# A change to a kernel

A Trainium2 kernel in Tile. Each change is traced through the code before it is run; then its result is given, and at the end why.

## The inputs

The reference program's inputs, by name, type and shape:

~~~text
x: float32 [64, 256, 320]
ctx_2048: float32 [64, 77, 512]
fside_S_0: float32 [256]
L0_xattn_Wq: float32 [320, 320]
L0_xattn_Wk: float32 [320, 512]
L0_xattn_Wv: float32 [320, 512]
L0_xattn_Wk_ip: float32 [320, 512]
L0_xattn_Wv_ip: float32 [320, 512]
L0_xattn_Wo: float32 [320, 320]
L0_xattn_bo: float32 [320]
L1_xattn_W_q: float32 [320, 320]
L1_xattn_W_k: float32 [512, 320]
L1_xattn_W_v: float32 [512, 320]
L1_xattn_W_k_ip: float32 [512, 320]
L1_xattn_W_v_ip: float32 [512, 320]
L1_xattn_W_out: float32 [320, 320]
L1_xattn_b_out: float32 [320]
~~~

## The kernel

This version passes the check below.

~~~python
from contextlib import ExitStack
import concourse.bass as bass
import concourse.tile as tile
from concourse import mybir
from concourse.masks import make_identity
from concourse._compat import with_exitstack
F32 = mybir.dt.float32
AF = mybir.ActivationFunctionType
ALU = mybir.AluOpType
AX = mybir.AxisListType
PSUM = bass.MemoryType.PSUM
H = 20
D = 16
C = 320
E = 512
S = 256
T = 77
NIP = 4
TT = T - NIP
P = 128
KE = E // P
PAD = 32
CP = H * PAD
CH = ((0, 128), (128, 128), (256, 64))
HALF = 64
CK = C + HALF
UNITS = ((0, 0), (0, 1), (1, 0), (1, 1), (2, 0))
SCALE = D**-0.5
SEM = 0.5
EPS = 1e-12
@with_exitstack
def tile_two_cross_attentions(ctx: ExitStack, tc: tile.TileContext, a: dict, out: bass.AP):
    nc = tc.nc
    x_in, c_in, cip_in = a["x"], a["ctx"], a["ctx_ip"]
    NB = x_in.shape[1] // S
    NP = NB // 2
    S2 = 2 * S
    const = ctx.enter_context(tc.tile_pool(name="const", bufs=1))
    big = ctx.enter_context(tc.tile_pool(name="big", bufs=2))
    xp = ctx.enter_context(tc.tile_pool(name="xp", bufs=3))
    ptp = ctx.enter_context(tc.tile_pool(name="ptp", bufs=6))
    sp = ctx.enter_context(tc.tile_pool(name="sp", bufs=4))
    small = ctx.enter_context(tc.tile_pool(name="small", bufs=4))
    psc = ctx.enter_context(tc.tile_pool(name="psc", bufs=2, space=PSUM))
    ptr = ctx.enter_context(tc.tile_pool(name="ptr", bufs=2, space=PSUM))
    pms = ctx.enter_context(tc.tile_pool(name="pms", bufs=2, space=PSUM))
    def load_chan(name):
        w = const.tile([P, 3, C], F32, tag=name, name=name)
        for i, (c0, n) in enumerate(CH):
            nc.sync.dma_start(w[:n, i, :], a[name][c0 : c0 + n, :])
        return w
    def load_ctx_weight(name, into=None):
        w = const.tile([P, KE, C], F32, tag=name, name=name) if into is None else into
        nc.sync.dma_start(w, a[name].rearrange("(k p) c -> p k c", p=P))
        return w
    def load_key_weight(name, into=None):
        w = const.tile([P, KE, CK], F32, tag=name, name=name) if into is None else into
        rows = a[name].rearrange("(k p) c -> p k c", p=P)
        nc.sync.dma_start(w[:, :, :C], rows)
        nc.sync.dma_start(w[:, :, C:], rows[:, :, C - HALF :])
        return w
    def load_out(name):
        w = const.tile([P, 3, C], F32, tag=name, name=name)
        for h in range(H):
            r = h % 8 * D
            nc.sync.dma_start(w[r : r + D, h // 8, :], a[name][h * PAD : h * PAD + D, :])
        return w
    def load_bias(name):
        w = const.tile([P, 3], F32, tag=name, name=name)
        for i, (c0, n) in enumerate(CH):
            nc.sync.dma_start(w[:n, i : i + 1], a[name][c0 : c0 + n, :])
        return w
    def load_pair(p):
        ct = big.tile([P, KE, 2, T], F32, tag="ct", name=f"ct{p}", bufs=3)
        nc.sync.dma_start(
            ct.rearrange("p k b t -> p k (b t)"),
            c_in[:, 2 * p * T : 2 * (p + 1) * T].rearrange("(k p) t -> p k t", p=P),
        )
        xt = xp.tile([P, 3, S2], F32, tag="x", name=f"x{p}")
        for i, (c0, n) in enumerate(CH):
            nc.sync.dma_start(xt[:n, i, :], x_in[c0 : c0 + n, p * S2 : (p + 1) * S2])
        return ct, xt
    wk, wv, wq, wo, bo = [None] * 2, [None] * 2, [None] * 2, [None] * 2, [None] * 2
    wk[0] = load_key_weight("wk0")
    loaded = {0: load_pair(0)}
    wq[0], wv[0] = load_chan("wq0"), load_ctx_weight("wv0")
    wo[0], bo[0] = load_out("wo0"), load_bias("bo0")
    stage = big.tile([P, 5 * S2], F32, tag="aT", name="stage")
    wkip = stage[:, : KE * CK].rearrange("p (k c) -> p k c", c=CK)
    cip = stage[:, KE * CK : KE * (CK + NIP * NB)].rearrange("p (k t) -> p k t", k=KE)
    load_key_weight("wkip1", wkip)
    nc.sync.dma_start(cip, cip_in.rearrange("(k p) t -> p k t", p=P))
    wk[1], wq[1], wv[1] = load_key_weight("wk1"), load_chan("wq1"), load_ctx_weight("wv1")
    wvip = load_ctx_weight("wvip1")
    wo[1], bo[1] = load_out("wo1"), load_bias("bo1")
    smask = const.tile([P, 2], F32, tag="smask", name="smask")
    nc.sync.dma_start(smask, a["smask"])
    ident = const.tile([P, P], F32, tag="ident", name="ident")
    make_identity(nc, ident)
    ones = const.tile([P, P], F32, tag="ones", name="ones")
    nc.vector.memset(ones, 1.0)
    def blocks(name, rows, n, width):
        m = const.tile([P, n], F32, tag=name, name=name)
        nc.gpsimd.memset(m, 1.0)
        nc.gpsimd.affine_select(
            out=m[:rows], in_=m[:rows], pattern=[[-width, n]], compare_op=ALU.is_ge,
            fill=0.0, base=0, channel_multiplier=1,
        )
        nc.gpsimd.affine_select(
            out=m[:rows], in_=m[:rows], pattern=[[width, n]], compare_op=ALU.is_ge,
            fill=0.0, base=width - 1, channel_multiplier=-1,
        )
        return m
    head_mask = blocks("head_mask", P, 8, D)
    nc.gpsimd.tensor_add(head_mask[:, :4], head_mask[:, :4], head_mask[:, 4:])
    ip_mask = blocks("ip_mask", H * NIP, H, NIP)
    vpad = [
        [const.tile([T, H // 2, 3, D], F32, tag=f"v{i}{b}", name=f"v{i}{b}") for b in range(2)] for i in range(2)
    ]
    vip_bd = [const.tile([H * NIP, C], F32, tag=f"vip{b}", name=f"vip{b}") for b in range(2)]
    for t in (*vpad[0], *vpad[1]):
        nc.vector.memset(t, 0.0)
    kipT = const.tile([P, 3, NIP * NB], F32, tag="kipT", name="kipT")
    rip = const.tile([P, NIP * NB], F32, tag="rip", name="rip")
    def image_tokens():
        for i in range(3):
            ps = pms.tile([P, 512], F32, tag="ms", name=f"kip_ps{i}")
            for k in range(KE):
                nc.tensor.matmul(
                    ps[:, : NIP * NB], wkip[:, k, i * P : (i + 1) * P], cip[:, k, :],
                    start=(k == 0), stop=(k == KE - 1),
                )
            nc.scalar.copy(kipT[:, i, :], ps[:, : NIP * NB])
        sq = big.tile([P, KE, NIP * NB], F32, tag="aT", name="cip_sq")
        nc.vector.tensor_mul(sq, cip, cip)
        ps = pms.tile([P, 512], F32, tag="ms", name="ss_ps")
        for k in range(KE):
            nc.tensor.matmul(ps[:, : NIP * NB], ones, sq[:, k, :], start=(k == 0), stop=(k == KE - 1))
        nc.vector.tensor_scalar_max(rip, ps[:, : NIP * NB], EPS * EPS)
        nc.scalar.activation(rip, rip, AF.Sqrt)
        nc.vector.reciprocal(rip, rip)
    def keys(l, p, ct):
        nt = (T, TT)[l]
        kT = big.tile([P, 3, 2, T], F32, tag=f"kT{l}", name=f"kT{l}_{p}")
        for i in range(3):
            ps = pms.tile([P, 512], F32, tag="ms", name=f"k_ps{l}_{p}_{i}")
            pv = ps[:, : 2 * nt].rearrange("p (b t) -> p b t", b=2)
            for k in range(KE):
                nc.tensor.matmul(
                    pv, wk[l][:, k, i * P : (i + 1) * P], ct[:, k, :, :nt],
                    start=(k == 0), stop=(k == KE - 1),
                )
            nc.scalar.copy(kT[:, i, :, :nt], pv)
        if l:
            nc.gpsimd.tensor_copy(
                kT[:, :, :, nt:],
                kipT[:, :, 2 * p * NIP : 2 * (p + 1) * NIP].rearrange("p i (b t) -> p i b t", b=2),
            )
        return kT
    def keys_by_head(l, p, b, kT):
        kbd = big.tile([P, 3, 4, T], F32, tag="kbd", name=f"kbd{l}_{p}_{b}", bufs=4)
        full = [P, 3, 4, T]
        nc.gpsimd.tensor_tensor(
            kbd,
            kT[:, :, b, :].unsqueeze(2).broadcast_to(full),
            head_mask[:, :4].unsqueeze(1).unsqueeze(3).broadcast_to(full),
            ALU.mult,
        )
        return kbd
    def values(l, p, b, ct):
        nt = (T, TT)[l]
        ps = pms.tile([P, 512], F32, tag="ms", name=f"v_ps{l}_{p}_{b}")
        for k in range(KE):
            nc.tensor.matmul(ps[:nt, :C], ct[:, k, b, :nt], wv[l][:, k, :], start=(k == 0), stop=(k == KE - 1))
        for e in range(2):
            nc.scalar.copy(
                vpad[l][b][:nt, :, 2 * e, :], ps[:nt, :C].rearrange("p (j e d) -> p j e d", e=2, d=D)[:, :, e, :]
            )
    def image_values(p, b, ct):
        n = H * NIP
        rep = small.tile([P, KE, H, NIP], F32, tag="rep", name=f"rep{p}_{b}", bufs=1)
        nc.gpsimd.tensor_copy(rep, ct[:, :, b, TT:].unsqueeze(2).broadcast_to([P, KE, H, NIP]))
        ps = pms.tile([P, 512], F32, tag="ms", name=f"vip_ps{p}_{b}")
        for k in range(KE):
            nc.tensor.matmul(
                ps[:n, :C], rep[:, k].rearrange("p h t -> p (h t)"), wvip[:, k, :],
                start=(k == 0), stop=(k == KE - 1),
            )
        nc.vector.tensor_mul(
            vip_bd[b].rearrange("p (h d) -> p h d", d=D),
            ps[:n, :C].rearrange("p (h d) -> p h d", d=D),
            ip_mask[:n].unsqueeze(2).broadcast_to([n, H, D]),
        )
    def gram(p, b, ct):
        ps = pms.tile([P, 512], F32, tag="ms", name=f"g_ps{p}_{b}")
        for k in range(KE):
            nc.tensor.matmul(ps[:TT, :T], ct[:, k, b, :TT], ct[:, k, b, :], start=(k == 0), stop=(k == KE - 1))
        g = small.tile([TT, T], F32, tag="gram", name=f"gram{p}_{b}", bufs=3)
        nc.vector.tensor_copy(g[:, :TT], ps[:TT, :TT])
        t0 = (2 * p + b) * NIP
        nc.vector.tensor_mul(g[:, TT:], ps[:TT, TT:T], rip[:TT, t0 : t0 + NIP])
        return g
    def queries(l, p, xt):
        qT = big.tile([P, 2, S2], F32, tag="q", name=f"q{l}_{p}")
        q2 = big.tile([P, 2, P], F32, tag="q2", name=f"q2{l}_{p}")
        for m in range(2):
            ps = pms.tile([P, 512], F32, tag="ms", name=f"q_ps{l}_{p}_{m}")
            for i, (_, kn) in enumerate(CH):
                nc.tensor.matmul(
                    ps, wq[l][:kn, i, m * P : (m + 1) * P], xt[:kn, i, :], start=(i == 0), stop=(i == 2)
                )
            nc.scalar.copy(qT[:, m, :], ps)
        ps = pms.tile([P, 512], F32, tag="ms", name=f"q_ps{l}_{p}_2")
        for i, (_, kn) in enumerate(CH):
            for s in range(2):
                nc.tensor.matmul(
                    ps[s * HALF : (s + 1) * HALF, :S].rearrange("p (b t) -> p b t", b=2),
                    wq[l][:kn, i, C - HALF :],
                    xt[:kn, i, :].rearrange("p (b s t) -> p b s t", b=2, s=2)[:, :, s, :],
                    start=(i == 0), stop=(i == 2),
                )
        nc.scalar.copy(q2.rearrange("p b t -> p (b t)"), ps[:, :S])
        return qT, q2
    def eight(t, b, u):
        part, s = UNITS[u]
        if part == 2:
            return t[:, b, :, 16:]
        return t[:, b, s, 8 * part : 8 * part + 8].rearrange("p (j g) ... -> p j g ...", j=2)
    def softmax(l, p, b, u, q, kbd, att):
        nt = (T, TT)[l]
        name = f"{l}_{p}_{b}{u}"
        part, s = UNITS[u]
        ps = psc.tile([P, 2, 512], F32, tag="sc", name=f"sc{name}")
        for j in range(2):
            r0, t0 = j * HALF, b * S + s * P
            rows = q[1][r0 : r0 + HALF, b, :] if part == 2 else q[0][r0 : r0 + HALF, part, t0 : t0 + P]
            nc.tensor.matmul(
                ps[:, j, : 4 * T], rows, kbd[r0 : r0 + HALF, part].rearrange("p g t -> p (g t)"),
                start=True, stop=True,
            )
        sc = ps[:, :, : 4 * T].rearrange("p j (g t) -> p j g t", t=T)
        mx = small.tile([P, 2, 4], F32, tag="mx", name=f"mx{name}")
        nc.vector.tensor_reduce(mx, sc[:, :, :, :nt], AX.X, ALU.max)
        w = sp.tile([P, 2, 4, T], F32, tag="w", name=f"w{name}")
        wt = w[:, :, :, :nt]
        full = [P, 2, 4, nt]
        nc.vector.tensor_tensor(wt, sc[:, :, :, :nt], mx.unsqueeze(3).broadcast_to(full), ALU.subtract)
        if l:
            nc.scalar.copy(eight(att, b, u), sc[:, :, :, nt:])
        nc.scalar.activation(wt, wt, AF.Exp, scale=SCALE)
        sm = small.tile([P, 2, 4], F32, tag="sm", name=f"sm{name}")
        nc.vector.tensor_reduce(sm, wt, AX.X, ALU.add)
        nc.vector.reciprocal(sm, sm)
        nc.gpsimd.tensor_tensor(wt, wt, sm.unsqueeze(3).broadcast_to(full), ALU.mult)
        return w
    def transposed(l, p, b, u, w, pts):
        nt = (T, TT)[l]
        part, s = UNITS[u]
        if part not in pts:
            pts[part] = ptp.tile([T, 8, S], F32, tag="pt", name=f"pt{l}_{p}_{b}_{part}")
        for j in range(2):
            ps = ptr.tile([P, 4, P], F32, tag="tr", name=f"tr{l}_{p}_{b}{u}_{j}")
            for i in range(4):
                nc.tensor.transpose(ps[:nt, i, :], w[:, j, i, :nt], ident)
            h0, at = (0, j) if part == 2 else (4 * j, s)
            nc.scalar.copy(pts[part][:nt, h0 : h0 + 4, at * P : (at + 1) * P], ps[:nt])
    def semantics(p, b, u, w, pts, g_sb, num, nrm):
        part, s = UNITS[u]
        ps = psc.tile([P, 2, 512], F32, tag="sc", name=f"sem{p}_{b}{u}")
        for j in range(2):
            for i in range(4):
                h, at = (i, j) if part == 2 else (4 * j + i, s)
                nc.tensor.matmul(
                    ps[:, j, i * T : (i + 1) * T], pts[part][:TT, h, at * P : (at + 1) * P], g_sb,
                    start=True, stop=True,
                )
        sm = ps[:, :, : 4 * T].rearrange("p j (g t) -> p j g t", t=T)
        nc.scalar.copy(eight(num, b, u), sm[:, :, :, TT:])
        prod = sp.tile([P, 2, 4, TT], F32, tag="prod", name=f"prod{p}_{b}{u}", bufs=1)
        nc.vector.tensor_tensor(prod, sm[:, :, :, :TT], w[:, :, :, :TT], ALU.mult)
        nc.vector.tensor_reduce(eight(nrm, b, u), prod, AX.X, ALU.add)
    def attend(l, p, b, part, pts, aT):
        nt, n = (T, TT)[l], CH[part][1]
        ps = pms.tile([P, 512], F32, tag="ms", name=f"pv{l}_{p}_{b}_{part}")
        for e in range(2):
            for j in range(n // PAD):
                nc.tensor.matmul(
                    ps[j * PAD : (j + 1) * PAD, :S],
                    vpad[l][b][:nt, 4 * part + j, e : e + 2, :].rearrange("p e d -> p (e d)"),
                    pts[part][:nt, 2 * j + e, :],
                    start=(e == 0), stop=(e == 1),
                )
        nc.scalar.copy(aT[:n, part, b * S : (b + 1) * S], ps[:n, :S])
    def image_weights(p, att, num, nrm):
        flat = "p b s h t -> p (b s h) t"
        r = nrm.rearrange("p b s h -> p (b s h)")
        nc.vector.tensor_scalar_max(r, r, EPS * EPS)
        nc.scalar.activation(r, r, AF.Sqrt)
        nc.vector.reciprocal(r, r)
        n3, a3 = num.rearrange(flat), att.rearrange(flat)
        full = [P, 4 * H, NIP]
        nc.vector.tensor_mul(n3, n3, r.unsqueeze(2).broadcast_to(full))
        nc.vector.scalar_tensor_tensor(n3, n3, SEM / SCALE, a3, ALU.mult, ALU.add)
        mx = small.tile([P, 4 * H], F32, tag="imx", name=f"imx{p}", bufs=2)
        nc.vector.tensor_reduce(mx, n3, AX.X, ALU.max)
        nc.vector.tensor_sub(n3, n3, mx.unsqueeze(2).broadcast_to(full))
        nc.scalar.activation(n3, n3, AF.Exp, scale=SCALE)
        nc.vector.tensor_reduce(mx, n3, AX.X, ALU.add)
        nc.vector.reciprocal(mx, mx)
        m4 = mx.rearrange("p (b s h) -> p b s h", b=2, s=2)
        nc.vector.tensor_mul(m4, m4, smask.unsqueeze(1).unsqueeze(3).broadcast_to([P, 2, 2, H]))
        nc.vector.tensor_mul(n3, n3, mx.unsqueeze(2).broadcast_to(full))
    def image_transposed(p, num):
        n = H * NIP
        ps = ptr.tile([P, 4, P], F32, tag="tr", name=f"itr{p}")
        for b in range(2):
            for s in range(2):
                nc.tensor.transpose(ps[:n, 2 * b + s, :], num[:, b, s].rearrange("p h t -> p (h t)"), ident)
        wT = big.tile([n, S2], F32, tag="iwT", name=f"iwT{p}", bufs=1)
        nc.scalar.copy(wT, ps[:n].rearrange("p j t -> p (j t)"))
        return wT
    def image_attend(p, wT, aT):
        for i, (c0, n) in enumerate(CH):
            ps = pms.tile([P, 512], F32, tag="ms", name=f"ipv{p}_{i}")
            for b in range(2):
                nc.tensor.matmul(
                    ps[:n, b * S : (b + 1) * S], vip_bd[b][:, c0 : c0 + n],
                    wT[:, b * S : (b + 1) * S], start=True, stop=True,
                )
            nc.vector.tensor_add(aT[:n, i, :], ps[:n], aT[:n, i, :])
    def project(l, p, aT, xt):
        for m, (c0, n) in enumerate(CH):
            ps = pms.tile([P, 512], F32, tag="ms", name=f"o_ps{l}_{p}_{m}")
            for k, (_, kn) in enumerate(CH):
                nc.tensor.matmul(ps[:n], wo[l][:kn, k, c0 : c0 + n], aT[:kn, k, :], start=(k == 0), stop=(k == 2))
            nc.vector.scalar_tensor_tensor(
                xt[:n, m, :], ps[:n], bo[l][:n, m : m + 1], xt[:n, m, :], ALU.add, ALU.add
            )
    def layer(l, p):
        ct, xt = loaded[p]
        kT = keys(l, p, ct)
        kbd = [keys_by_head(l, p, 0, kT), None]
        yield
        for b in range(2):
            values(l, p, b, ct)
        att = num = nrm = g_sb = None
        if l:
            for b in range(2):
                image_values(p, b, ct)
            g_sb = [gram(p, b, ct) for b in range(2)]
            att = small.tile([P, 2, 2, H, NIP], F32, tag="att", name=f"att{p}", bufs=2)
            num = small.tile([P, 2, 2, H, NIP], F32, tag="num", name=f"num{p}", bufs=2)
            nrm = small.tile([P, 2, 2, H], F32, tag="nrm", name=f"nrm{p}", bufs=2)
        yield
        q = queries(l, p, xt)
        aT = big.tile([P, 3, S2], F32, tag="aT", name=f"aT{l}_{p}")
        yield
        pts = [{}, {}]
        def after(b, u, w):
            part, s = UNITS[u]
            if l:
                semantics(p, b, u, w, pts[b], g_sb[b], num, nrm)
            if s or part == 2:
                attend(l, p, b, part, pts[b], aT)
        last = None
        for b in range(2):
            for u in range(len(UNITS)):
                w = softmax(l, p, b, u, q, kbd[b], att)
                if (b, u) == (0, 3):
                    kbd[1] = keys_by_head(l, p, 1, kT)
                if last:
                    transposed(l, p, *last, pts[last[0]])
                yield
                if last:
                    after(*last)
                last = (b, u, w)
                yield
        transposed(l, p, *last, pts[last[0]])
        yield
        after(*last)
        yield
        if l:
            image_weights(p, att, num, nrm)
            yield
            wT = image_transposed(p, num)
            yield
            image_attend(p, wT, aT)
            yield
        project(l, p, aT, xt)
        if l:
            for i, (c0, n) in enumerate(CH):
                nc.sync.dma_start(out[c0 : c0 + n, p * S2 : (p + 1) * S2], xt[:n, i, :])
            del loaded[p]
    image_tokens()
    for p in range(NP + 1):
        if p + 1 < NP:
            loaded[p + 1] = load_pair(p + 1)
        running = [layer(l, q) for l, q in ((0, p), (1, p - 1)) if 0 <= q < NP]
        while running:
            running = [g for g in running if next(g, True) is None]
def kernel(**inputs):
    import numpy as np
    import concourse.bacc as bacc
    from concourse.bass_utils import run_bass_kernel_spmd
    given = {k: np.asarray(v) for k, v in inputs.items()}
    nb = given["x"].shape[0]
    ctx_rows = given["ctx_2048"].reshape(nb * T, E)
    ip_rows = given["ctx_2048"][:, TT:, :].reshape(nb * NIP, E)
    def padded(w):
        rows = np.zeros((H, PAD, C), w.dtype)
        rows[:, :D] = w.reshape(H, D, C)
        return rows.reshape(CP, C)
    laid = {
        "x": given["x"].reshape(nb * S, C).T,
        "ctx": ctx_rows.T,
        "ctx_ip": ip_rows.T,
        "smask": given["fside_S_0"].reshape(S // P, P).T,
        "wq0": given["L0_xattn_Wq"].T,
        "wk0": given["L0_xattn_Wk"].T,
        "wv0": given["L0_xattn_Wv"].T,
        "wo0": padded(given["L0_xattn_Wo"].T),
        "bo0": given["L0_xattn_bo"].reshape(C, 1),
        "wq1": given["L1_xattn_W_q"],
        "wk1": given["L1_xattn_W_k"],
        "wv1": given["L1_xattn_W_v"],
        "wkip1": given["L1_xattn_W_k_ip"],
        "wvip1": given["L1_xattn_W_v_ip"],
        "wo1": padded(given["L1_xattn_W_out"]),
        "bo1": given["L1_xattn_b_out"].reshape(C, 1),
    }
    nc = bacc.Bacc("TRN2", target_bir_lowering=False, num_devices=1)
    arrays, aps = {}, {}
    for name, v in laid.items():
        v = np.ascontiguousarray(v)
        arrays[f"in_{name}_dram"] = v
        aps[name] = nc.dram_tensor(
            f"in_{name}_dram", v.shape, mybir.dt.from_np(v.dtype), kind="ExternalInput"
        ).ap()
    out = nc.dram_tensor("out_0_dram", (C, nb * S), F32, kind="ExternalOutput").ap()
    with tile.TileContext(nc) as tc:
        tile_two_cross_attentions(tc, aps, out)
    r = run_bass_kernel_spmd(nc, [arrays], core_ids=[0])
    got = r.results[0]["out_0_dram"]
    return np.ascontiguousarray(got.T).reshape(nb, S, C)
~~~

## The check

Each version is built for the chip and then run in the instruction-level simulator with its race detector on. The run must end, and the outputs must be finite and agree with the reference within bounds. A version can fail by a data race, a semaphore race, a deadlock, NaN or inf, wrong values, a read of memory that it has not written, or a refusal by the build. The simulator fills memory that was never written with NaN and refuses most reads of bytes that still belong to an earlier tile. Tile gives a tile its slot at its first write; tiles of one tag take their slots in the order in which the code first writes them, while other ready work may be reordered; a deadlock over slots is found when the kernel is built.

## Change 1, to the kernel above

~~~diff
--- before.py
+++ after.py
@@ -21,10 +21,13 @@
 KE = E // P
 PAD = 32
 CP = H * PAD
-CH = ((0, 128), (128, 128), (256, 64))
 HALF = 64
+CH = (0, 128, 192)
 CK = C + HALF
+GV = T + D + 1
 UNITS = ((0, 0), (0, 1), (1, 0), (1, 1), (2, 0))
+NU = 2 * len(UNITS)
+LAG = NU + 3
 SCALE = D**-0.5
 SEM = 0.5
 EPS = 1e-12
@@ -37,17 +40,24 @@
     S2 = 2 * S
     const = ctx.enter_context(tc.tile_pool(name="const", bufs=1))
     big = ctx.enter_context(tc.tile_pool(name="big", bufs=2))
-    xp = ctx.enter_context(tc.tile_pool(name="xp", bufs=3))
-    ptp = ctx.enter_context(tc.tile_pool(name="ptp", bufs=6))
-    sp = ctx.enter_context(tc.tile_pool(name="sp", bufs=4))
+    sp = ctx.enter_context(tc.tile_pool(name="sp", bufs=2))
     small = ctx.enter_context(tc.tile_pool(name="small", bufs=4))
     psc = ctx.enter_context(tc.tile_pool(name="psc", bufs=2, space=PSUM))
+    dram = ctx.enter_context(tc.tile_pool(name="dram", bufs=1, space=bass.MemoryType.DRAM))
     ptr = ctx.enter_context(tc.tile_pool(name="ptr", bufs=2, space=PSUM))
     pms = ctx.enter_context(tc.tile_pool(name="pms", bufs=2, space=PSUM))
     def load_chan(name):
         w = const.tile([P, 3, C], F32, tag=name, name=name)
-        for i, (c0, n) in enumerate(CH):
-            nc.sync.dma_start(w[:n, i, :], a[name][c0 : c0 + n, :])
+        nc.vector.memset(w[:HALF, 2, :], 0.0)
+        nc.sync.dma_start(w[:, :2, :], a[name][: 2 * P, :].rearrange("(i p) c -> p i c", p=P))
+        nc.sync.dma_start(w[HALF:, 2, :], a[name][2 * P :, :])
+        return w
+    def load_out(name):
+        w = const.tile([P, 3, C], F32, tag=name, name=name)
+        nc.vector.memset(w[:HALF, 2, :], 0.0)
+        for h in range(H):
+            r = h % 8 * D + HALF * (h >= 16)
+            nc.sync.dma_start(w[r : r + D, h // 8, :], a[name][h * PAD : h * PAD + D, :])
         return w
     def load_ctx_weight(name, into=None):
         w = const.tile([P, KE, C], F32, tag=name, name=name) if into is None else into
@@ -59,39 +69,36 @@
         nc.sync.dma_start(w[:, :, :C], rows)
         nc.sync.dma_start(w[:, :, C:], rows[:, :, C - HALF :])
         return w
-    def load_out(name):
-        w = const.tile([P, 3, C], F32, tag=name, name=name)
-        for h in range(H):
-            r = h % 8 * D
-            nc.sync.dma_start(w[r : r + D, h // 8, :], a[name][h * PAD : h * PAD + D, :])
-        return w
     def load_bias(name):
         w = const.tile([P, 3], F32, tag=name, name=name)
-        for i, (c0, n) in enumerate(CH):
-            nc.sync.dma_start(w[:n, i : i + 1], a[name][c0 : c0 + n, :])
+        for i, c0 in enumerate(CH):
+            nc.sync.dma_start(w[:, i : i + 1], a[name][c0 : c0 + P, :])
         return w
-    def load_pair(p):
-        ct = big.tile([P, KE, 2, T], F32, tag="ct", name=f"ct{p}", bufs=3)
+    cts, xts = {}, {}
+    def load_context(p):
+        ct = cts[p] = big.tile([P, KE, 2, T], F32, tag="ct", name=f"ct{p}", bufs=3)
         nc.sync.dma_start(
             ct.rearrange("p k b t -> p k (b t)"),
             c_in[:, 2 * p * T : 2 * (p + 1) * T].rearrange("(k p) t -> p k t", p=P),
         )
-        xt = xp.tile([P, 3, S2], F32, tag="x", name=f"x{p}")
-        for i, (c0, n) in enumerate(CH):
-            nc.sync.dma_start(xt[:n, i, :], x_in[c0 : c0 + n, p * S2 : (p + 1) * S2])
-        return ct, xt
+    def load_x(p):
+        xt = xts[p] = big.tile([P, 3, S2], F32, tag="x", name=f"x{p}", bufs=3)
+        for i, c0 in enumerate(CH):
+            nc.sync.dma_start(xt[:, i, :], x_in[c0 : c0 + P, p * S2 : (p + 1) * S2])
     wk, wv, wq, wo, bo = [None] * 2, [None] * 2, [None] * 2, [None] * 2, [None] * 2
     wk[0] = load_key_weight("wk0")
-    loaded = {0: load_pair(0)}
+    load_context(0)
+    load_x(0)
     wq[0], wv[0] = load_chan("wq0"), load_ctx_weight("wv0")
-    wo[0], bo[0] = load_out("wo0"), load_bias("bo0")
-    stage = big.tile([P, 5 * S2], F32, tag="aT", name="stage")
-    wkip = stage[:, : KE * CK].rearrange("p (k c) -> p k c", c=CK)
-    cip = stage[:, KE * CK : KE * (CK + NIP * NB)].rearrange("p (k t) -> p k t", k=KE)
+    wkip = big.tile([P, KE, CK], F32, tag="x", name="wkip", bufs=3)
+    wvip = big.tile([P, KE, C], F32, tag="x", name="wvip", bufs=3)
+    cip = big.tile([P, KE, NIP * NB], F32, tag="q1", name="cip")
+    wk[1], wv[1] = load_key_weight("wk1"), load_ctx_weight("wv1")
+    load_ctx_weight("wvip1", wvip)
     load_key_weight("wkip1", wkip)
     nc.sync.dma_start(cip, cip_in.rearrange("(k p) t -> p k t", p=P))
-    wk[1], wq[1], wv[1] = load_key_weight("wk1"), load_chan("wq1"), load_ctx_weight("wv1")
-    wvip = load_ctx_weight("wvip1")
+    wo[0], bo[0] = load_out("wo0"), load_bias("bo0")
+    wq[1] = load_chan("wq1")
     wo[1], bo[1] = load_out("wo1"), load_bias("bo1")
     smask = const.tile([P, 2], F32, tag="smask", name="smask")
     nc.sync.dma_start(smask, a["smask"])
@@ -114,12 +121,12 @@
     head_mask = blocks("head_mask", P, 8, D)
     nc.gpsimd.tensor_add(head_mask[:, :4], head_mask[:, :4], head_mask[:, 4:])
     ip_mask = blocks("ip_mask", H * NIP, H, NIP)
-    vpad = [
-        [const.tile([T, H // 2, 3, D], F32, tag=f"v{i}{b}", name=f"v{i}{b}") for b in range(2)] for i in range(2)
-    ]
-    vip_bd = [const.tile([H * NIP, C], F32, tag=f"vip{b}", name=f"vip{b}") for b in range(2)]
-    for t in (*vpad[0], *vpad[1]):
-        nc.vector.memset(t, 0.0)
+    vpad = [const.tile([T, H // 2, 3, D], F32, tag=f"v{b}", name=f"v{b}") for b in range(2)]
+    gv = [const.tile([TT, H, GV], F32, tag=f"gv{b}", name=f"gv{b}") for b in range(2)]
+    for b in range(2):
+        nc.vector.memset(vpad[b], 0.0)
+        nc.vector.memset(gv[b][:, :, GV - 1 :], 1.0)
+    vip_rows = dram.tile([NIP * NB, C], F32, tag="vip_rows", name="vip_rows")
     kipT = const.tile([P, 3, NIP * NB], F32, tag="kipT", name="kipT")
     rip = const.tile([P, NIP * NB], F32, tag="rip", name="rip")
     def image_tokens():
@@ -131,7 +138,17 @@
                     start=(k == 0), stop=(k == KE - 1),
                 )
             nc.scalar.copy(kipT[:, i, :], ps[:, : NIP * NB])
-        sq = big.tile([P, KE, NIP * NB], F32, tag="aT", name="cip_sq")
+        for r0 in range(0, NIP * NB, P):
+            n = min(P, NIP * NB - r0)
+            ps = pms.tile([P, 512], F32, tag="ms", name=f"vip_ps{r0}")
+            for k in range(KE):
+                nc.tensor.matmul(
+                    ps[:n, :C], cip[:, k, r0 : r0 + n], wvip[:, k, :], start=(k == 0), stop=(k == KE - 1)
+                )
+            rows = small.tile([P, C], F32, tag="num", name=f"vip_rows{r0}", bufs=2)
+            nc.scalar.copy(rows[:n], ps[:n, :C])
+            nc.sync.dma_start(vip_rows[r0 : r0 + n, :], rows[:n])
+        sq = wkip.rearrange("p k c -> p (k c)")[:, : KE * NIP * NB].rearrange("p (k t) -> p k t", k=KE)
         nc.vector.tensor_mul(sq, cip, cip)
         ps = pms.tile([P, 512], F32, tag="ms", name="ss_ps")
         for k in range(KE):
@@ -139,97 +156,120 @@
         nc.vector.tensor_scalar_max(rip, ps[:, : NIP * NB], EPS * EPS)
         nc.scalar.activation(rip, rip, AF.Sqrt)
         nc.vector.reciprocal(rip, rip)
-    def keys(l, p, ct):
+    kTs, kbds, qs, vips, aTs = {}, {}, {}, {}, {}
+    def keys(l, p, i):
         nt = (T, TT)[l]
-        kT = big.tile([P, 3, 2, T], F32, tag=f"kT{l}", name=f"kT{l}_{p}")
-        for i in range(3):
-            ps = pms.tile([P, 512], F32, tag="ms", name=f"k_ps{l}_{p}_{i}")
-            pv = ps[:, : 2 * nt].rearrange("p (b t) -> p b t", b=2)
-            for k in range(KE):
-                nc.tensor.matmul(
-                    pv, wk[l][:, k, i * P : (i + 1) * P], ct[:, k, :, :nt],
-                    start=(k == 0), stop=(k == KE - 1),
-                )
-            nc.scalar.copy(kT[:, i, :, :nt], pv)
+        if i == 0:
+            kTs[l] = big.tile([P, 3, 2, T], F32, tag=f"kT{l}", name=f"kT{l}_{p}", bufs=1)
+        kT = kTs[l]
+        ps = pms.tile([P, 512], F32, tag="ms", name=f"k_ps{l}_{p}_{i}")
+        pv = ps[:, : 2 * nt].rearrange("p (b t) -> p b t", b=2)
+        for k in range(KE):
+            nc.tensor.matmul(
+                pv, wk[l][:, k, i * P : (i + 1) * P], cts[p][:, k, :, :nt], start=(k == 0), stop=(k == KE - 1)
+            )
+        nc.scalar.copy(kT[:, i, :, :nt], pv)
+        if i < 2:
+            return
         if l:
             nc.gpsimd.tensor_copy(
                 kT[:, :, :, nt:],
                 kipT[:, :, 2 * p * NIP : 2 * (p + 1) * NIP].rearrange("p i (b t) -> p i b t", b=2),
             )
-        return kT
-    def keys_by_head(l, p, b, kT):
-        kbd = big.tile([P, 3, 4, T], F32, tag="kbd", name=f"kbd{l}_{p}_{b}", bufs=4)
+    def keys_by_head(l, p, b):
+        kbd = kbds[l, b] = big.tile([P, 3, 4, T], F32, tag=f"kbd{l}", name=f"kbd{l}_{p}_{b}")
         full = [P, 3, 4, T]
         nc.gpsimd.tensor_tensor(
             kbd,
-            kT[:, :, b, :].unsqueeze(2).broadcast_to(full),
+            kTs[l][:, :, b, :].unsqueeze(2).broadcast_to(full),
             head_mask[:, :4].unsqueeze(1).unsqueeze(3).broadcast_to(full),
             ALU.mult,
         )
-        return kbd
-    def values(l, p, b, ct):
+    def values(l, p, b):
         nt = (T, TT)[l]
         ps = pms.tile([P, 512], F32, tag="ms", name=f"v_ps{l}_{p}_{b}")
         for k in range(KE):
-            nc.tensor.matmul(ps[:nt, :C], ct[:, k, b, :nt], wv[l][:, k, :], start=(k == 0), stop=(k == KE - 1))
+            nc.tensor.matmul(
+                ps[:nt, :C], cts[p][:, k, b, :nt], wv[l][:, k, :], start=(k == 0), stop=(k == KE - 1)
+            )
+        if l:
+            nc.scalar.copy(
+                gv[b][:, :, T : T + D], ps[:nt, :C].rearrange("p (h d) -> p h d", d=D)
+            )
+            return
+        v = ps[:nt, :C].rearrange("p (j e d) -> p j e d", e=2, d=D)
         for e in range(2):
-            nc.scalar.copy(
-                vpad[l][b][:nt, :, 2 * e, :], ps[:nt, :C].rearrange("p (j e d) -> p j e d", e=2, d=D)[:, :, e, :]
-            )
-    def image_values(p, b, ct):
-        n = H * NIP
-        rep = small.tile([P, KE, H, NIP], F32, tag="rep", name=f"rep{p}_{b}", bufs=1)
-        nc.gpsimd.tensor_copy(rep, ct[:, :, b, TT:].unsqueeze(2).broadcast_to([P, KE, H, NIP]))
-        ps = pms.tile([P, 512], F32, tag="ms", name=f"vip_ps{p}_{b}")
-        for k in range(KE):
-            nc.tensor.matmul(
-                ps[:n, :C], rep[:, k].rearrange("p h t -> p (h t)"), wvip[:, k, :],
-                start=(k == 0), stop=(k == KE - 1),
-            )
-        nc.vector.tensor_mul(
-            vip_bd[b].rearrange("p (h d) -> p h d", d=D),
-            ps[:n, :C].rearrange("p (h d) -> p h d", d=D),
-            ip_mask[:n].unsqueeze(2).broadcast_to([n, H, D]),
-        )
-    def gram(p, b, ct):
+            nc.scalar.copy(vpad[b][:nt, :, 2 * e, :], v[:, :, e, :])
+    def image_values(p, b):
+        n, r0 = H * NIP, (2 * p + b) * NIP
+        vip = vips[p, b] = big.tile([n, C], F32, tag="vip", name=f"vip{p}_{b}", bufs=3)
+        for h in range(H):
+            nc.sync.dma_start(vip[h * NIP : (h + 1) * NIP, :], vip_rows[r0 : r0 + NIP, :])
+        v = vip.rearrange("p (h d) -> p h d", d=D)
+        nc.gpsimd.tensor_tensor(v, v, ip_mask[:n].unsqueeze(2).broadcast_to([n, H, D]), ALU.mult)
+    def gram(p, b):
+        ct = cts[p]
         ps = pms.tile([P, 512], F32, tag="ms", name=f"g_ps{p}_{b}")
         for k in range(KE):
             nc.tensor.matmul(ps[:TT, :T], ct[:, k, b, :TT], ct[:, k, b, :], start=(k == 0), stop=(k == KE - 1))
-        g = small.tile([TT, T], F32, tag="gram", name=f"gram{p}_{b}", bufs=3)
+        g = small.tile([TT, T], F32, tag="gram", name=f"gram{p}_{b}", bufs=2)
         nc.vector.tensor_copy(g[:, :TT], ps[:TT, :TT])
         t0 = (2 * p + b) * NIP
         nc.vector.tensor_mul(g[:, TT:], ps[:TT, TT:T], rip[:TT, t0 : t0 + NIP])
-        return g
-    def queries(l, p, xt):
-        qT = big.tile([P, 2, S2], F32, tag="q", name=f"q{l}_{p}")
-        q2 = big.tile([P, 2, P], F32, tag="q2", name=f"q2{l}_{p}")
-        for m in range(2):
-            ps = pms.tile([P, 512], F32, tag="ms", name=f"q_ps{l}_{p}_{m}")
-            for i, (_, kn) in enumerate(CH):
+        nc.gpsimd.tensor_copy(gv[b][:, :, :T], g.unsqueeze(1).broadcast_to([TT, H, T]))
+    def queries(l, p, m):
+        xt = xts[p]
+        ps = pms.tile([P, 512], F32, tag="ms", name=f"q_ps{l}_{p}_{m}")
+        if m < 2:
+            if m == 0:
+                qs[l, p] = (
+                    big.tile([P, 2, S2], F32, tag=f"q{l}", name=f"q{l}_{p}"),
+                    big.tile([P, 2, P], F32, tag=f"qs{l}", name=f"qs{l}_{p}"),
+                )
+            for i in range(3):
                 nc.tensor.matmul(
-                    ps, wq[l][:kn, i, m * P : (m + 1) * P], xt[:kn, i, :], start=(i == 0), stop=(i == 2)
+                    ps, wq[l][:, i, m * P : (m + 1) * P], xt[:, i, :], start=(i == 0), stop=(i == 2)
                 )
-            nc.scalar.copy(qT[:, m, :], ps)
-        ps = pms.tile([P, 512], F32, tag="ms", name=f"q_ps{l}_{p}_2")
-        for i, (_, kn) in enumerate(CH):
+            nc.scalar.copy(qs[l, p][0][:, m, :], ps)
+            return
+        for i in range(3):
             for s in range(2):
                 nc.tensor.matmul(
                     ps[s * HALF : (s + 1) * HALF, :S].rearrange("p (b t) -> p b t", b=2),
-                    wq[l][:kn, i, C - HALF :],
-                    xt[:kn, i, :].rearrange("p (b s t) -> p b s t", b=2, s=2)[:, :, s, :],
+                    wq[l][:, i, C - HALF :],
+                    xt[:, i, :].rearrange("p (b s t) -> p b s t", b=2, s=2)[:, :, s, :],
                     start=(i == 0), stop=(i == 2),
                 )
-        nc.scalar.copy(q2.rearrange("p b t -> p (b t)"), ps[:, :S])
-        return qT, q2
+        nc.scalar.copy(qs[l, p][1].rearrange("p b t -> p (b t)"), ps[:, :S])
+    def project(l, p, m):
+        aT, xt = aTs[l, p], xts[p]
+        ps = pms.tile([P, 512], F32, tag="ms", name=f"o_ps{l}_{p}_{m}")
+        for k in range(3):
+            nc.tensor.matmul(ps, wo[l][:, k, CH[m] : CH[m] + P], aT[:, k, :], start=(k == 0), stop=(k == 2))
+        nc.vector.scalar_tensor_tensor(
+            xt[:, m, :], ps, bo[l][:, m : m + 1], xt[:, m, :], ALU.add, ALU.add
+        )
+        if l:
+            r0, c0 = (HALF, 2 * P) if m == 2 else (0, CH[m])
+            nc.sync.dma_start(out[c0 : c0 + P - r0, p * S2 : (p + 1) * S2], xt[r0:, m, :])
     def eight(t, b, u):
         part, s = UNITS[u]
         if part == 2:
             return t[:, b, :, 16:]
         return t[:, b, s, 8 * part : 8 * part + 8].rearrange("p (j g) ... -> p j g ...", j=2)
-    def softmax(l, p, b, u, q, kbd, att):
+    stats = {}
+    ws, pts = {}, {}
+    def scores(l, p, b, u):
         nt = (T, TT)[l]
         name = f"{l}_{p}_{b}{u}"
         part, s = UNITS[u]
+        q, kbd = qs[l, p], kbds[l, b]
+        if l and (b, u) == (0, 0):
+            stats[p] = (
+                small.tile([P, 2, 2, H, NIP], F32, tag="att", name=f"att{p}", bufs=2),
+                big.tile([P, 2, 2, H, NIP + D + 1], F32, tag="sums", name=f"sums{p}", bufs=2),
+                small.tile([P, 2, 2, H], F32, tag="nrm", name=f"nrm{p}", bufs=2),
+            )
         ps = psc.tile([P, 2, 512], F32, tag="sc", name=f"sc{name}")
         for j in range(2):
             r0, t0 = j * HALF, b * S + s * P
@@ -241,65 +281,110 @@
         sc = ps[:, :, : 4 * T].rearrange("p j (g t) -> p j g t", t=T)
         mx = small.tile([P, 2, 4], F32, tag="mx", name=f"mx{name}")
         nc.vector.tensor_reduce(mx, sc[:, :, :, :nt], AX.X, ALU.max)
-        w = sp.tile([P, 2, 4, T], F32, tag="w", name=f"w{name}")
-        wt = w[:, :, :, :nt]
-        full = [P, 2, 4, nt]
-        nc.vector.tensor_tensor(wt, sc[:, :, :, :nt], mx.unsqueeze(3).broadcast_to(full), ALU.subtract)
+        w = ws[l] = sp.tile([P, 2, 4, T], F32, tag=f"w{l}", name=f"w{name}")
+        nc.vector.tensor_tensor(
+            w[:, :, :, :nt], sc[:, :, :, :nt], mx.unsqueeze(3).broadcast_to([P, 2, 4, nt]), ALU.subtract
+        )
         if l:
-            nc.scalar.copy(eight(att, b, u), sc[:, :, :, nt:])
+            nc.scalar.copy(eight(stats[p][0], b, u), sc[:, :, :, nt:])
+    def exponential(l):
+        wt = ws[l][:, :, :, : (T, TT)[l]]
         nc.scalar.activation(wt, wt, AF.Exp, scale=SCALE)
-        sm = small.tile([P, 2, 4], F32, tag="sm", name=f"sm{name}")
-        nc.vector.tensor_reduce(sm, wt, AX.X, ALU.add)
+    def normalize(g):
+        w = ws[0]
+        sm = small.tile([P, 2, 4], F32, tag="sm", name=f"sm{g}")
+        nc.vector.tensor_reduce(sm, w, AX.X, ALU.add)
         nc.vector.reciprocal(sm, sm)
-        nc.gpsimd.tensor_tensor(wt, wt, sm.unsqueeze(3).broadcast_to(full), ALU.mult)
-        return w
-    def transposed(l, p, b, u, w, pts):
+        nc.gpsimd.tensor_tensor(w, w, sm.unsqueeze(3).broadcast_to([P, 2, 4, T]), ALU.mult)
+    def transposed(l, p, b, u, w):
         nt = (T, TT)[l]
         part, s = UNITS[u]
-        if part not in pts:
-            pts[part] = ptp.tile([T, 8, S], F32, tag="pt", name=f"pt{l}_{p}_{b}_{part}")
+        if l:
+            pt = pts[l] = sp.tile([TT, 8, P], F32, tag="pt1", name=f"pt1_{p}_{b}_{u}")
         for j in range(2):
             ps = ptr.tile([P, 4, P], F32, tag="tr", name=f"tr{l}_{p}_{b}{u}_{j}")
             for i in range(4):
                 nc.tensor.transpose(ps[:nt, i, :], w[:, j, i, :nt], ident)
-            h0, at = (0, j) if part == 2 else (4 * j, s)
-            nc.scalar.copy(pts[part][:nt, h0 : h0 + 4, at * P : (at + 1) * P], ps[:nt])
-    def semantics(p, b, u, w, pts, g_sb, num, nrm):
-        part, s = UNITS[u]
+            if l:
+                to = pt[:, 4 * j : 4 * j + 4, :]
+            else:
+                four, at = (4, j) if part == 2 else (2 * part + j, s)
+                if at == 0:
+                    pts[0, four] = sp.tile([T, 4, S], F32, tag="pt0", name=f"pt0_{p}_{b}_{four}", bufs=4)
+                to = pts[0, four][:, :, at * P : (at + 1) * P]
+            nc.scalar.copy(to, ps[:nt])
+    def semantics(p, b, u, w):
+        _, sums, nrm = stats[p]
         ps = psc.tile([P, 2, 512], F32, tag="sc", name=f"sem{p}_{b}{u}")
+        part, _ = UNITS[u]
         for j in range(2):
             for i in range(4):
-                h, at = (i, j) if part == 2 else (4 * j + i, s)
+                h = 16 + i if part == 2 else 8 * part + 4 * j + i
                 nc.tensor.matmul(
-                    ps[:, j, i * T : (i + 1) * T], pts[part][:TT, h, at * P : (at + 1) * P], g_sb,
+                    ps[:, j, i * GV : (i + 1) * GV], pts[1][:, 4 * j + i, :], gv[b][:, h, :],
                     start=True, stop=True,
                 )
-        sm = ps[:, :, : 4 * T].rearrange("p j (g t) -> p j g t", t=T)
-        nc.scalar.copy(eight(num, b, u), sm[:, :, :, TT:])
+        sm = ps[:, :, : 4 * GV].rearrange("p j (g t) -> p j g t", t=GV)
+        nc.scalar.copy(eight(sums, b, u), sm[:, :, :, TT:])
         prod = sp.tile([P, 2, 4, TT], F32, tag="prod", name=f"prod{p}_{b}{u}", bufs=1)
         nc.vector.tensor_tensor(prod, sm[:, :, :, :TT], w[:, :, :, :TT], ALU.mult)
         nc.vector.tensor_reduce(eight(nrm, b, u), prod, AX.X, ALU.add)
-    def attend(l, p, b, part, pts, aT):
-        nt, n = (T, TT)[l], CH[part][1]
-        ps = pms.tile([P, 512], F32, tag="ms", name=f"pv{l}_{p}_{b}_{part}")
-        for e in range(2):
-            for j in range(n // PAD):
-                nc.tensor.matmul(
-                    ps[j * PAD : (j + 1) * PAD, :S],
-                    vpad[l][b][:nt, 4 * part + j, e : e + 2, :].rearrange("p e d -> p (e d)"),
-                    pts[part][:nt, 2 * j + e, :],
-                    start=(e == 0), stop=(e == 1),
-                )
-        nc.scalar.copy(aT[:n, part, b * S : (b + 1) * S], ps[:n, :S])
-    def image_weights(p, att, num, nrm):
-        flat = "p b s h t -> p (b s h) t"
-        r = nrm.rearrange("p b s h -> p (b s h)")
+    def attend(p, b, parts):
+        if (0, p) not in aTs:
+            aTs[0, p] = big.tile([P, 3, S2], F32, tag="aT0", name=f"aT0_{p}", bufs=1)
+        ps = pms.tile([P, 512], F32, tag="ms", name=f"pv{p}_{b}_{parts[0]}")
+        for n, i in enumerate(parts):
+            for e in range(2):
+                for j in range(4):
+                    pair = CH[i] // PAD + j
+                    nc.tensor.matmul(
+                        ps[j * PAD : (j + 1) * PAD, n * S : (n + 1) * S],
+                        vpad[b][:, pair, e : e + 2, :].rearrange("p e d -> p (e d)"),
+                        pts[0, pair // 2][:, pair % 2 * 2 + e, :],
+                        start=(e == 0), stop=(e == 1),
+                    )
+        n = len(parts)
+        nc.scalar.copy(
+            aTs[0, p][:, parts[0] : parts[0] + n, b * S : (b + 1) * S],
+            ps[:, : n * S].rearrange("p (n t) -> p n t", n=n),
+        )
+    recs = {}
+    def text_output(p, b):
+        sums = stats[p][1]
+        if b == 0:
+            recs[p] = small.tile([P, 2, 2, H], F32, tag="rec", name=f"rec{p}", bufs=2)
+            aTs[1, p] = big.tile([P, 3, S2], F32, tag="aT1", name=f"aT1_{p}", bufs=1)
+        rec = recs[p]
+        nc.vector.reciprocal(rec[:, b], sums[:, b, :, :, NIP + D])
+        an = big.tile([P, 2, H, D], F32, tag="an", name=f"an{p}_{b}", bufs=1)
+        for s in range(2):
+            nc.gpsimd.tensor_tensor(
+                an[:, s], sums[:, b, s, :, NIP : NIP + D],
+                rec[:, b, s].unsqueeze(2).broadcast_to([P, H, D]), ALU.mult,
+            )
+        return an
+    def text_transposed(p, b, an):
+        for s in range(2):
+            ps = ptr.tile([P, 4, P], F32, tag="tr", name=f"atr{p}_{b}{s}")
+            for i in range(3):
+                nc.tensor.transpose(ps[:, i, :], an[:, s].rearrange("p h d -> p (h d)")[:, CH[i] : CH[i] + P], ident)
+            t0 = b * S + s * P
+            nc.scalar.copy(aTs[1, p][:, :, t0 : t0 + P], ps[:, :3])
+    def image_weights(p):
+        att, sums, nrm = stats[p]
+        flat = "p b s h -> p (b s h)"
+        num = small.tile([P, 2, 2, H, NIP], F32, tag="num", name=f"num{p}", bufs=2)
+        n3 = num.rearrange("p b s h t -> p (b s h) t")
+        s3, a3 = (t.rearrange("p b s h t -> p (b s h) t") for t in (sums, att))
+        r, rec = nrm.rearrange(flat), recs[p].rearrange(flat)
+        nc.vector.tensor_mul(r, r, rec)
+        nc.vector.tensor_mul(r, r, rec)
         nc.vector.tensor_scalar_max(r, r, EPS * EPS)
         nc.scalar.activation(r, r, AF.Sqrt)
         nc.vector.reciprocal(r, r)
-        n3, a3 = num.rearrange(flat), att.rearrange(flat)
+        nc.vector.tensor_mul(r, r, rec)
         full = [P, 4 * H, NIP]
-        nc.vector.tensor_mul(n3, n3, r.unsqueeze(2).broadcast_to(full))
+        nc.vector.tensor_mul(n3, s3[:, :, :NIP], r.unsqueeze(2).broadcast_to(full))
         nc.vector.scalar_tensor_tensor(n3, n3, SEM / SCALE, a3, ALU.mult, ALU.add)
         mx = small.tile([P, 4 * H], F32, tag="imx", name=f"imx{p}", bufs=2)
         nc.vector.tensor_reduce(mx, n3, AX.X, ALU.max)
@@ -310,6 +395,7 @@
         m4 = mx.rearrange("p (b s h) -> p b s h", b=2, s=2)
         nc.vector.tensor_mul(m4, m4, smask.unsqueeze(1).unsqueeze(3).broadcast_to([P, 2, 2, H]))
         nc.vector.tensor_mul(n3, n3, mx.unsqueeze(2).broadcast_to(full))
+        return num
     def image_transposed(p, num):
         n = H * NIP
         ps = ptr.tile([P, 4, P], F32, tag="tr", name=f"itr{p}")
@@ -319,85 +405,118 @@
         wT = big.tile([n, S2], F32, tag="iwT", name=f"iwT{p}", bufs=1)
         nc.scalar.copy(wT, ps[:n].rearrange("p j t -> p (j t)"))
         return wT
-    def image_attend(p, wT, aT):
-        for i, (c0, n) in enumerate(CH):
-            ps = pms.tile([P, 512], F32, tag="ms", name=f"ipv{p}_{i}")
+    def image_attend(p, wT, i):
+        ps = pms.tile([P, 512], F32, tag="ms", name=f"ipv{p}_{i}")
+        for b in range(2):
+            nc.tensor.matmul(
+                ps[:, b * S : (b + 1) * S], vips[p, b][:, CH[i] : CH[i] + P],
+                wT[:, b * S : (b + 1) * S], start=True, stop=True,
+            )
+        aT = aTs[1, p]
+        nc.vector.tensor_add(aT[:, i, :], ps, aT[:, i, :])
+    made = {}
+    def fillers(k, p):
+        f = ([], [])
+        def add(half, q, fn, *args):
+            if 0 <= q < NP:
+                f[half].append((fn, args))
+        if k == 0:
+            add(0, p - 1, gram, p - 1, 0)
+            add(0, p - 1, values, 1, p - 1, 0)
+            add(1, p - 1, project, 0, p - 1, 0)
+        elif k == 1:
+            add(0, p - 1, project, 0, p - 1, 1)
+            add(1, p - 1, project, 0, p - 1, 2)
+            add(1, p, keys_by_head, 0, p, 1)
+        elif k == 2:
+            add(0, p - 1, queries, 1, p - 1, 0)
+            add(1, p - 1, queries, 1, p - 1, 1)
+            add(1, p - 1, queries, 1, p - 1, 2)
+        elif k == 3:
+            add(0, p + 1, keys, 0, p + 1, 0)
+            add(0, p, values, 0, p, 1)
+            add(1, p + 1, keys, 0, p + 1, 1)
+            add(1, p + 1, keys, 0, p + 1, 2)
+        elif k == 4:
+            add(0, p - 1, keys_by_head, 1, p - 1, 1)
+            add(0, p - 1, gram, p - 1, 1)
+            add(0, p - 1, values, 1, p - 1, 1)
+            add(1, p - 2, lambda: made.update(wT=image_transposed(p - 2, made["num"])))
+            for i in range(3):
+                add(1, p - 2, lambda i=i: image_attend(p - 2, made["wT"], i))
+        elif k == 5:
+            add(0, p - 2, project, 1, p - 2, 0)
+            add(1, p - 2, project, 1, p - 2, 1)
+        elif k == 6:
+            add(0, p - 2, project, 1, p - 2, 2)
+            add(1, p + 1, load_x, p + 1)
+            add(1, p + 1, keys_by_head, 0, p + 1, 0)
+            add(1, p + 1, values, 0, p + 1, 0)
+        elif k == 7:
+            for i in range(3):
+                add(i > 0, p, keys, 1, p, i)
             for b in range(2):
-                nc.tensor.matmul(
-                    ps[:n, b * S : (b + 1) * S], vip_bd[b][:, c0 : c0 + n],
-                    wT[:, b * S : (b + 1) * S], start=True, stop=True,
-                )
-            nc.vector.tensor_add(aT[:n, i, :], ps[:n], aT[:n, i, :])
-    def project(l, p, aT, xt):
-        for m, (c0, n) in enumerate(CH):
-            ps = pms.tile([P, 512], F32, tag="ms", name=f"o_ps{l}_{p}_{m}")
-            for k, (_, kn) in enumerate(CH):
-                nc.tensor.matmul(ps[:n], wo[l][:kn, k, c0 : c0 + n], aT[:kn, k, :], start=(k == 0), stop=(k == 2))
-            nc.vector.scalar_tensor_tensor(
-                xt[:n, m, :], ps[:n], bo[l][:n, m : m + 1], xt[:n, m, :], ALU.add, ALU.add
-            )
-    def layer(l, p):
-        ct, xt = loaded[p]
-        kT = keys(l, p, ct)
-        kbd = [keys_by_head(l, p, 0, kT), None]
-        yield
-        for b in range(2):
-            values(l, p, b, ct)
-        att = num = nrm = g_sb = None
-        if l:
-            for b in range(2):
-                image_values(p, b, ct)
-            g_sb = [gram(p, b, ct) for b in range(2)]
-            att = small.tile([P, 2, 2, H, NIP], F32, tag="att", name=f"att{p}", bufs=2)
-            num = small.tile([P, 2, 2, H, NIP], F32, tag="num", name=f"num{p}", bufs=2)
-            nrm = small.tile([P, 2, 2, H], F32, tag="nrm", name=f"nrm{p}", bufs=2)
-        yield
-        q = queries(l, p, xt)
-        aT = big.tile([P, 3, S2], F32, tag="aT", name=f"aT{l}_{p}")
-        yield
-        pts = [{}, {}]
-        def after(b, u, w):
-            part, s = UNITS[u]
-            if l:
-                semantics(p, b, u, w, pts[b], g_sb[b], num, nrm)
-            if s or part == 2:
-                attend(l, p, b, part, pts[b], aT)
-        last = None
-        for b in range(2):
-            for u in range(len(UNITS)):
-                w = softmax(l, p, b, u, q, kbd[b], att)
-                if (b, u) == (0, 3):
-                    kbd[1] = keys_by_head(l, p, 1, kT)
-                if last:
-                    transposed(l, p, *last, pts[last[0]])
-                yield
-                if last:
-                    after(*last)
-                last = (b, u, w)
-                yield
-        transposed(l, p, *last, pts[last[0]])
-        yield
-        after(*last)
-        yield
-        if l:
-            image_weights(p, att, num, nrm)
-            yield
-            wT = image_transposed(p, num)
-            yield
-            image_attend(p, wT, aT)
-            yield
-        project(l, p, aT, xt)
-        if l:
-            for i, (c0, n) in enumerate(CH):
-                nc.sync.dma_start(out[c0 : c0 + n, p * S2 : (p + 1) * S2], xt[:n, i, :])
-            del loaded[p]
+                add(1, p, image_values, p, b)
+        elif k == 8:
+            add(0, p + 1, queries, 0, p + 1, 0)
+            add(1, p, keys_by_head, 1, p, 0)
+        else:
+            add(0, p + 1, queries, 0, p + 1, 1)
+            add(1, p + 1, queries, 0, p + 1, 2)
+        return f
+    def unit(g):
+        return (g // NU, g % NU // len(UNITS), g % len(UNITS)) if 0 <= g < NP * NU else None
+    for i in range(3):
+        keys(0, 0, i)
+    keys_by_head(0, 0, 0)
+    values(0, 0, 0)
+    for m in range(3):
+        queries(0, 0, m)
     image_tokens()
-    for p in range(NP + 1):
-        if p + 1 < NP:
-            loaded[p + 1] = load_pair(p + 1)
-        running = [layer(l, q) for l, q in ((0, p), (1, p - 1)) if 0 <= q < NP]
-        while running:
-            running = [g for g in running if next(g, True) is None]
+    an = []
+    last0 = last1 = None
+    for g in range(NP * NU + LAG + 4):
+        p, k = divmod(g, NU)
+        if k == 0 and p + 1 < NP:
+            load_context(p + 1)
+        first, second = fillers(k, p)
+        now0, now1 = unit(g), unit(g - LAG)
+        if now0:
+            scores(0, *now0)
+        if now1:
+            scores(1, *now1)
+        if last1:
+            transposed(1, *last1)
+        if now0:
+            exponential(0)
+        for fn, args in first:
+            fn(*args)
+        if last0:
+            transposed(0, *last0)
+        if now1:
+            exponential(1)
+        if now0:
+            normalize(g)
+        for args in an:
+            text_transposed(*args)
+        an = []
+        if last1:
+            q, b, u, w = last1
+            semantics(q, b, u, w)
+            if u == len(UNITS) - 1:
+                an.append((q, b, text_output(q, b)))
+                if b:
+                    made["num"] = image_weights(q)
+        if last0:
+            q, b, u, _ = last0
+            if u == 1:
+                attend(q, b, (0,))
+            elif u == len(UNITS) - 1:
+                attend(q, b, (1, 2))
+        for fn, args in second:
+            fn(*args)
+        last0 = (*now0, ws[0]) if now0 else None
+        last1 = (*now1, ws[1]) if now1 else None
 def kernel(**inputs):
     import numpy as np
     import concourse.bacc as bacc
~~~

### Trace

1. Hunks in order.
 - `CH` becomes offsets (0, 128, 192). `GV` = 94, `NU` = 10 and `LAG` = 13 are new.
 - Pools: `xp` and `ptp` go, `sp` has 2 buffers, and a DRAM pool is added.
 - `load_chan` and `load_out` zero `w[:HALF, 2, :]`. The x, bias and output loads use whole 128-row chunks.
 - `wkip` and `wvip` take tag `x` (3 slots). `cip` takes tag `q1`.
 - `gv` replaces the second `vpad`. `vip_rows` in DRAM replaces the replicated image-value matmul, and `sq` reuses `wkip`.
 - Keys, queries and projections are split by chunk. `vip` has 3 slots, `aT0`, `aT1`, `kT0` and `kT1` one each, `pt0` four.
 - Layer 1 normalises after semantics, through `sums`, `rec` and `an`.
 - The generators become a loop over g with `fillers`.

2. Overlapping chunks. Chunk 2 of x holds channels 192..319, so 192..255 appear twice. `wq` chunk 2 has rows 0..63 zero and 64..127 = channels 256..319, so the duplicates add nothing. For `wo`, h = 16 gives r = 0 + 64, again the upper half. `project` m = 1 and m = 2 both update channels 192..255, each with the matching columns and bias, so the copies stay equal. The store for m = 2 sends `xt[64:, 2]` to rows 256..319. Every read row is written: the zeros by `memset`, the rest by DMA.

3. Layer 0 attention. Heads 4f..4f+3 go to `pts[0, f]`. Pair q uses f = q // 2 and column q % 2 * 2 + e, which is head 2q + e. Chunk 2 starts at pair 192 // 32 = 6, so pairs 6..9 give heads 12..19, matching `wo`. In one bank, n = 1's `start` clears has_written bits, not data, as the Trainium skill's PSUM page states; n = 0's two-matmul sum is already finished, so nothing is lost.

4. `pt0` slots: f = 0,1 at u = 0, f = 2,3 at u = 2, f = 4 at u = 4. f = 4 takes a slot freed by `attend(q, b, (0,))` at last u = 1. The next b's first two tiles need f = 1's slot and f = 2's; the latter is freed by `attend(q, b, (1, 2))` one iteration earlier. No cycle.

5. Semantics. `4 * GV` = 376 fp32 per j fits a 512-column bank. Columns 73..76 are the image gram, 77..92 the values, 93 the ones from `nc.vector.memset(gv[b][:, :, GV - 1 :], 1.0)`. `sums` holds 21 = NIP + D + 1, and index `NIP + D` = 20 is the ones column, hence the exponential sum. With unnormalised w, `nrm` scales as the sum squared; two multiplications by `rec` undo it, and the final `r * rec` normalises the numerators. The algebra agrees with the old form.

6. Timing of `gv`. For pair q, `gram(q, 0)` runs at g = 10q+10 and the b = 0 semantics from 10q+14 to 10q+18; the next write is at 10q+20. `gram(q, 1)` runs at 10q+14 and its semantics from 10q+19 to 10q+23; the next write is at 10q+24, one iteration later. Program order gives the correct version, and Tile adds the waits.

7. Keys and queries. `kT0` of q+1 is begun at 10q+3, after `keys_by_head(0, q, 1)` at 10q+1. `kT1` of q is made at 10q+7 and last read at 10q+14, before 10q+17. `kbd1` (q, 0) is made at 10q+8 and read 10q+13..17; (q, 1) is made at 10q+14 and read 10q+18..22. The rewrite of `kbds[1, 0]` at 10q+18 follows its last use. Layer 1 queries at 10q+12 follow all three layer 0 projections (10q+10 and 10q+11) and precede scores at 10q+13.

8. `vpad[0]` of q is last read at 10q+5 and rewritten at 10q+6. `vpad[1]` is last read at 10q+10 and rewritten at 10q+13. `aT0` of q starts at 10q+2, after `project(0, q-1, 2)` at 10q+1. `aT1` of q is first written by `text_transposed` at 10q+19, after `project(1, q-1, 2)` at 10q+16.

9. Tag `x`: x0, wvip, wkip, then x1 at g = 6 after `image_tokens`. x2 at g = 16 takes the other staging slot. x3 in the second half of g = 26 follows `project(1, 0, 2)` in the first half. No wait on later code. `sq` overwrites `wkip` after the kip matmuls, a tracked write after read.

10. Tag `vip`, three slots: is this a deadlock? v00 and v01 are written at g = 7, v10 and v11 at g = 17, but v00 is freed only by `image_attend(0, ...)` at g = 24. So v11's loads wait for work written seven iterations later. What does that work need? `image_weights(0)` at g = 23, `aT1` of pair 0 and `wT`; none reads v11. v11 is first needed at g = 34. Were the sync loads held in code order, `load_context(2)` at g = 20 would sit behind v11 and stall `keys(0, 2, 0)` at g = 23, ahead of `image_attend(0)`. But among these loads only first writes within one tag keep code order; other ready loads may go ahead. v20 at g = 27 then finds v01's slot. The dependency graph has no cycle, though this is the tightest spot.

11. Image values. `vip_rows` is a Tile DRAM tile, written before the loop by `nc.sync.dma_start(vip_rows[r0 : r0 + n, :], rows[:n])` and read as the same tile, so the load is ordered by semaphore rather than by queue. Rows (2p+b)*4..+3 are copied to all 20 heads, and `ip_mask` keeps each head's columns, as the old product did. GpSimd touches SBUF only here, in `normalize`, and in the gram broadcast.

12. Space per partition, with at most 64 batches (old `stage` held 2560 floats): const ≈ 62.1 kB, big 99,040 B, sp 36,768 B, small ≈ 8 kB, about 206 kB against about 212,800 B usable. It fits by about 7 kB. PSUM: 4 + 2 + 2 = 8 banks.

13. The tail. g ends at 10NP+16. The last semantics and `image_weights` come at 10NP+13, text and image transposes at 10NP+14, projections at +15 and +16. All output chunks are stored. `made["num"]` is set one iteration before use.

14. Weighing. No wrong index, unwritten read or cyclic wait was found. The riskiest new access is the fourth `vip` tile awaiting a later release; it closes because `image_attend(p - 2, made["wT"], i)` depends on nothing behind it except through queue order, which may be rearranged. The forecast is a pass, with residual risk of a build-time deadlock there.

Verdict before the run: it passes the check (chance of passing: 72 in 100).

### Result

The version passed the check. It also gave the right result on a Trainium2 chip.

## Why change 1 passed

A near version read memory that it had not written, or went out of bounds:

~~~text
RuntimeError: Attempt to read data for sbuf tensor aT0_0_354 (id: 51) accessed memory that's partially uninitialized
~~~

From that version to this one:

~~~diff
--- before.py
+++ after.py
@@ -422,17 +422,19 @@
                 f[half].append((fn, args))
         if k == 0:
-            add(0, p - 1, project, 0, p - 1, 0)
-            add(1, p - 1, project, 0, p - 1, 1)
+            add(0, p - 1, gram, p - 1, 0)
+            add(0, p - 1, values, 1, p - 1, 0)
+            add(1, p - 1, project, 0, p - 1, 0)
         elif k == 1:
-            add(0, p - 1, project, 0, p - 1, 2)
-            add(1, p - 1, queries, 1, p - 1, 0)
+            add(0, p - 1, project, 0, p - 1, 1)
+            add(1, p - 1, project, 0, p - 1, 2)
             add(1, p, keys_by_head, 0, p, 1)
         elif k == 2:
-            add(0, p - 1, queries, 1, p - 1, 1)
-            add(0, p, values, 0, p, 1)
+            add(0, p - 1, queries, 1, p - 1, 0)
+            add(1, p - 1, queries, 1, p - 1, 1)
             add(1, p - 1, queries, 1, p - 1, 2)
         elif k == 3:
             add(0, p + 1, keys, 0, p + 1, 0)
-            add(0, p + 1, keys, 0, p + 1, 1)
+            add(0, p, values, 0, p, 1)
+            add(1, p + 1, keys, 0, p + 1, 1)
             add(1, p + 1, keys, 0, p + 1, 2)
         elif k == 4:
@@ -459,9 +461,7 @@
             add(0, p + 1, queries, 0, p + 1, 0)
             add(1, p, keys_by_head, 1, p, 0)
-            add(1, p + 1, queries, 0, p + 1, 2)
         else:
             add(0, p + 1, queries, 0, p + 1, 1)
-            add(1, p, gram, p, 0)
-            add(1, p, values, 1, p, 0)
+            add(1, p + 1, queries, 0, p + 1, 2)
         return f
     def unit(g):
~~~

The tightest place is g = 10q+10. There `last0` is `(q, 1, 4)`, and `attend(q, b, (1, 2))` writes chunks 1 and 2 of `aT0` for b = 1. `project(0, q, 0)` contracts all three chunks over 512 columns, so it must be traced after that call. The loop runs `first`, then `attend`, then `second`. `add(1, p - 1, project, 0, p - 1, 0)` puts the projection in `second`.

The near version had `add(0, p - 1, project, 0, p - 1, 0)`, in `first` of the same g. Its matmuls read `aT[:, 1, :]` and `aT[:, 2, :]` with columns 256..511 still unwritten. The message names `aT0_0_354`, "partially uninitialized", which fits pair 0 at g = 10; the message does not name the reading instruction, but only the matmuls of `project` read an `aT0` tile.

The deciding rule comes from the code and Tile's dependency tracking: a read traced before a write gets no wait on that write. The repair also moves projection 1 to 10q+11, where projection 2 already was, and puts all three layer 1 query chunks at 10q+12. `gram` and `values` for b = 0 move to 10q+10, still ahead of their first use in `semantics` at 10q+14.

The trace in hindsight. The forecast was right, but no step tested `attend` against `project` inside g = 10q+10. Step 7 places the projections at 10q+10 and 10q+11, and step 8 covers only the slot's reuse.

Step 10 is false in "`load_context(2)` at g = 20" and "`keys(0, 2, 0)` at g = 23": those are g = 10 and g = 13. At 20 and 23 the code has `load_context(3)` and `keys(0, 3, 0)`, if `NP` exceeds 3. Step 11 is false in "GpSimd touches SBUF only here, in `normalize`, and in the gram broadcast": `keys`, `keys_by_head` and `text_output` use it too. Step 1 is false in that output loads use whole 128-row chunks: `load_out` still loads 16 rows per head, and the store for m = 2 sends 64 rows.

The pass settles the doubts on `vip` slots and space at the tested size. Step 10's release from queue order rested on the builder reordering loads.

To carry over. When work is split into slots run before and after other calls of one iteration, check for each consumer that the last partial write of its tile is traced earlier within that same iteration, not merely in the same iteration number.
